# Carrying the conv residual of the next batch into the tail of the current batch's expert loop, with PSUM banks and output semaphores renumbered

A Trainium2 kernel in raw Bass, reviewed for correctness before it was run.

## The reference

~~~python
import numpy as np
import jax
import jax.numpy as jnp
def _softmax(x, axis=-1):
    return jax.nn.softmax(x, axis=axis)
def _gelu(x):
    return jax.nn.gelu(x, approximate=True)
def _silu(x):
    return jax.nn.silu(x)
def _sigmoid(x):
    return jax.nn.sigmoid(x)
def _layernorm(x, axis=-1, eps=1e-05):
    m = jnp.mean(x, axis=axis, keepdims=True)
    v = jnp.var(x, axis=axis, keepdims=True)
    return (x - m) / jnp.sqrt(v + eps)
def _scatter_add(tgt, idx, src, axis=0):
    return tgt.at[idx].add(src)
def _segment_sum(src, seg, n):
    return jax.ops.segment_sum(src, seg, n)
kernel_name = 'mk_conv_attn_hybrid_d2_conv_nchw512_r2_37b21f'
def setup_inputs(seed: int=0):
    np.random.seed(seed)
    _w = jnp.asarray
    def _rec_inputs():
        import jax
        import jax.numpy as jnp
        _gk = jax.random.key(seed)
        x = -0.000125 + 0.9999 * jax.random.normal(jax.random.fold_in(_gk, 1), (16, 256, 32, 32), jnp.float32)
        return x
    x = _rec_inputs()
    def _L0_conv_setup():
        import jax, jax.numpy as jnp
        import numpy as np
        def conv1x1(x, W, b):
            return jnp.einsum('bchw,oc->bohw', x, W) + b[None, :, None, None]
        key = jax.random.key(seed)
        ks = jax.random.split(key, 10)
        B, C, H, W = (16, 256, 32, 32)
        c = C // 8
        s_in = 1.0 / np.sqrt(C)
        s_c = 1.0 / np.sqrt(c)
        return {'x': jax.random.normal(ks[0], (B, C, H, W), dtype=jnp.float32), 'Wq': jax.random.normal(ks[1], (c, C), dtype=jnp.float32) * s_in, 'bq': jax.random.normal(ks[2], (c,), dtype=jnp.float32) * 0.01, 'Wk': jax.random.normal(ks[3], (c, C), dtype=jnp.float32) * s_in, 'bk': jax.random.normal(ks[4], (c,), dtype=jnp.float32) * 0.01, 'Wv': jax.random.normal(ks[5], (c, C), dtype=jnp.float32) * s_in, 'bv': jax.random.normal(ks[6], (c,), dtype=jnp.float32) * 0.01, 'Wo': jax.random.normal(ks[7], (C, c), dtype=jnp.float32) * s_c, 'bo': jax.random.normal(ks[8], (C,), dtype=jnp.float32) * 0.01, 'gamma': jax.random.uniform(ks[9], (1,), dtype=jnp.float32)}
    _L0_conv_all = _L0_conv_setup()
    _L0_conv_in = {k: v for k, v in _L0_conv_all.items() if k in ('Wq', 'bq', 'Wk', 'bk', 'Wv', 'bv', 'Wo', 'bo', 'gamma')}
    del _L0_conv_all
    def _L1_attn_setup():
        import jax, jax.numpy as jnp
        import numpy as np
        B, S, D = (2, 1024, 256)
        H = 8
        G = 4
        LAMBDA_INIT = 0.2
        EPS = 1e-05
        key = jax.random.key(seed)
        ks = jax.random.split(key, 16)
        n = jax.random.normal
        return {'x': n(ks[0], (B, S, D), jnp.float32), 'K1_w': n(ks[1], (D, D), jnp.float32) * 0.02, 'K1_b': n(ks[2], (D,), jnp.float32) * 0.02, 'Q1_w': n(ks[3], (D, D), jnp.float32) * 0.02, 'K2_w': n(ks[4], (D, D), jnp.float32) * 0.02, 'K2_b': n(ks[5], (D,), jnp.float32) * 0.02, 'Q2_w': n(ks[6], (D, D), jnp.float32) * 0.02, 'V_w': n(ks[7], (D, D), jnp.float32) * 0.02, 'lambda_q1': n(ks[8], (H, 1), jnp.float32), 'lambda_k1': n(ks[9], (H, 1), jnp.float32), 'lambda_q2': n(ks[10], (H, 1), jnp.float32), 'lambda_k2': n(ks[11], (H, 1), jnp.float32), 'gn_w': jnp.ones((D,), jnp.float32), 'gn_b': jnp.zeros((D,), jnp.float32), 'out_w': n(ks[12], (D, D), jnp.float32) * 0.02, 'out_b': n(ks[13], (D,), jnp.float32) * 0.02}
    _L1_attn_all = _L1_attn_setup()
    _L1_attn_in = {k: v for k, v in _L1_attn_all.items() if k in ('K1_w', 'K1_b', 'Q1_w', 'K2_w', 'K2_b', 'Q2_w', 'V_w', 'lambda_q1', 'lambda_k1', 'lambda_q2', 'lambda_k2', 'gn_w', 'gn_b', 'out_w', 'out_b')}
    del _L1_attn_all
    def _L1_ffn_setup():
        import jax, jax.numpy as jnp
        import numpy as np
        B, T, D = (4, 512, 256)
        E, TOP_K, H = (8, 2, 128)
        key = jax.random.key(seed)
        ks = jax.random.split(key, 8)
        s = 0.02
        return {'x': jax.random.normal(ks[0], (B, T, D), dtype=jnp.float32), 'router': jax.random.normal(ks[1], (D, E), dtype=jnp.float32) * s, 'shared_gate': jax.random.normal(ks[2], (D, H), dtype=jnp.float32) * s, 'shared_up': jax.random.normal(ks[3], (D, H), dtype=jnp.float32) * s, 'shared_down': jax.random.normal(ks[4], (H, D), dtype=jnp.float32) * s, 'W_gate': jax.random.normal(ks[5], (E, D, H), dtype=jnp.float32) * s, 'W_up': jax.random.normal(ks[6], (E, D, H), dtype=jnp.float32) * s, 'W_down': jax.random.normal(ks[7], (E, H, D), dtype=jnp.float32) * s}
    _L1_ffn_all = _L1_ffn_setup()
    _L1_ffn_in = {k: v for k, v in _L1_ffn_all.items() if k in ('router', 'shared_gate', 'shared_up', 'shared_down', 'W_gate', 'W_up', 'W_down')}
    del _L1_ffn_all
    return {'x': x, 'L0_conv_Wq': _L0_conv_in['Wq'], 'L0_conv_bq': _L0_conv_in['bq'], 'L0_conv_Wk': _L0_conv_in['Wk'], 'L0_conv_bk': _L0_conv_in['bk'], 'L0_conv_Wv': _L0_conv_in['Wv'], 'L0_conv_bv': _L0_conv_in['bv'], 'L0_conv_Wo': _L0_conv_in['Wo'], 'L0_conv_bo': _L0_conv_in['bo'], 'L0_conv_gamma': _L0_conv_in['gamma'], 'L1_attn_K1_w': _L1_attn_in['K1_w'], 'L1_attn_K1_b': _L1_attn_in['K1_b'], 'L1_attn_Q1_w': _L1_attn_in['Q1_w'], 'L1_attn_K2_w': _L1_attn_in['K2_w'], 'L1_attn_K2_b': _L1_attn_in['K2_b'], 'L1_attn_Q2_w': _L1_attn_in['Q2_w'], 'L1_attn_V_w': _L1_attn_in['V_w'], 'L1_attn_lambda_q1': _L1_attn_in['lambda_q1'], 'L1_attn_lambda_k1': _L1_attn_in['lambda_k1'], 'L1_attn_lambda_q2': _L1_attn_in['lambda_q2'], 'L1_attn_lambda_k2': _L1_attn_in['lambda_k2'], 'L1_attn_gn_w': _L1_attn_in['gn_w'], 'L1_attn_gn_b': _L1_attn_in['gn_b'], 'L1_attn_out_w': _L1_attn_in['out_w'], 'L1_attn_out_b': _L1_attn_in['out_b'], 'L1_ffn_router': _L1_ffn_in['router'], 'L1_ffn_shared_gate': _L1_ffn_in['shared_gate'], 'L1_ffn_shared_up': _L1_ffn_in['shared_up'], 'L1_ffn_shared_down': _L1_ffn_in['shared_down'], 'L1_ffn_W_gate': _L1_ffn_in['W_gate'], 'L1_ffn_W_up': _L1_ffn_in['W_up'], 'L1_ffn_W_down': _L1_ffn_in['W_down']}
def reference(x, L0_conv_Wq, L0_conv_bq, L0_conv_Wk, L0_conv_bk, L0_conv_Wv, L0_conv_bv, L0_conv_Wo, L0_conv_bo, L0_conv_gamma, L1_attn_K1_w, L1_attn_K1_b, L1_attn_Q1_w, L1_attn_K2_w, L1_attn_K2_b, L1_attn_Q2_w, L1_attn_V_w, L1_attn_lambda_q1, L1_attn_lambda_k1, L1_attn_lambda_q2, L1_attn_lambda_k2, L1_attn_gn_w, L1_attn_gn_b, L1_attn_out_w, L1_attn_out_b, L1_ffn_router, L1_ffn_shared_gate, L1_ffn_shared_up, L1_ffn_shared_down, L1_ffn_W_gate, L1_ffn_W_up, L1_ffn_W_down):
    import jax
    import jax.numpy as jnp
    def _L0_conv_ref(x, Wq, bq, Wk, bk, Wv, bv, Wo, bo, gamma):
        import jax, jax.numpy as jnp
        import numpy as np
        def conv1x1(x, W, b):
            return jnp.einsum('bchw,oc->bohw', x, W) + b[None, :, None, None]
        B, C, H, W = x.shape
        c = Wq.shape[0]
        N = H * W
        queries = conv1x1(x, Wq, bq).reshape(B, c, N)
        keys = conv1x1(x, Wk, bk).reshape(B, N, c)
        attn = jax.nn.softmax(jnp.einsum('bcn,bnd->bcd', queries, keys), axis=-1)
        values = conv1x1(x, Wv, bv).reshape(B, c, N)
        out = jnp.einsum('bcd,bdn->bcn', attn, values).reshape(B, c, H, W)
        out = conv1x1(out, Wo, bo)
        return out * gamma + x
    def _L1_attn_ref(x, K1_w, K1_b, Q1_w, K2_w, K2_b, Q2_w, V_w, lambda_q1, lambda_k1, lambda_q2, lambda_k2, gn_w, gn_b, out_w, out_b):
        import jax, jax.numpy as jnp
        import numpy as np
        B, S, D = (2, 1024, 256)
        H = 8
        G = 4
        LAMBDA_INIT = 0.2
        EPS = 1e-05
        b, s, d = x.shape
        hd = d // H
        def heads(t):
            return t.reshape(b, s, H, hd).transpose(0, 2, 1, 3)
        q1 = heads(x @ Q1_w.T)
        k1 = heads(x @ K1_w.T + K1_b)
        q2 = heads(x @ Q2_w.T)
        k2 = heads(x @ K2_w.T + K2_b)
        v = heads(x @ V_w.T)
        scale = hd ** 0.5
        a1 = jax.nn.softmax(jnp.einsum('bhqd,bhkd->bhqk', q1, k1) / scale, axis=-1)
        a2 = jax.nn.softmax(jnp.einsum('bhqd,bhkd->bhqk', q2, k2) / scale, axis=-1)
        lam = jnp.exp(lambda_q1 * lambda_k1) - jnp.exp(lambda_q2 * lambda_k2) + LAMBDA_INIT
        attn = a1 - lam.reshape(1, H, 1, 1) * a2
        o = jnp.einsum('bhqk,bhkd->bhqd', attn, v)
        o = o.transpose(0, 2, 1, 3).reshape(b, s, d)
        xc = o.transpose(0, 2, 1).reshape(b, G, d // G, s)
        mu = xc.mean(axis=(2, 3), keepdims=True)
        var = xc.var(axis=(2, 3), keepdims=True)
        xn = ((xc - mu) * jax.lax.rsqrt(var + EPS)).reshape(b, d, s)
        xn = xn * gn_w[None, :, None] + gn_b[None, :, None]
        y = xn.transpose(0, 2, 1) @ out_w.T + out_b
        return y
    def _L1_ffn_ref(x, router, shared_gate, shared_up, shared_down, W_gate, W_up, W_down):
        import jax, jax.numpy as jnp
        import numpy as np
        B, T, D = (4, 512, 256)
        E, TOP_K, H = (8, 2, 128)
        b, t, d = x.shape
        n = b * t
        x_flat = x.reshape(n, d)
        shared_out = jax.nn.silu(x_flat @ shared_gate) * (x_flat @ shared_up) @ shared_down
        probs = jax.nn.softmax(x_flat @ router, axis=-1)
        topk_scores, topk_idx = jax.lax.top_k(probs, TOP_K)
        combine = jnp.zeros((n, E), dtype=x.dtype)
        combine = combine.at[jnp.arange(n)[:, None], topk_idx].set(topk_scores)
        gate = jax.nn.silu(jnp.einsum('nd,edh->enh', x_flat, W_gate))
        up = jnp.einsum('nd,edh->enh', x_flat, W_up)
        y = jnp.einsum('enh,ehd->end', gate * up, W_down)
        routed_out = jnp.einsum('ne,end->nd', combine, y)
        return (shared_out + routed_out).reshape(b, t, d)
    def _gn(v, G=32, eps=1e-05):
        B_, C_, H_, W_ = v.shape
        g = v.reshape(B_, G, C_ // G, H_, W_)
        m = jnp.mean(g, axis=(2, 3, 4), keepdims=True)
        s = jnp.var(g, axis=(2, 3, 4), keepdims=True)
        return ((g - m) / jnp.sqrt(s + eps)).reshape(v.shape)
    def _ln_c(v, eps=1e-06):
        m = jnp.mean(v, axis=1, keepdims=True)
        s = jnp.var(v, axis=1, keepdims=True)
        return (v - m) / jnp.sqrt(s + eps)
    def _ln_t(v, eps=1e-05):
        m = jnp.mean(v, axis=-1, keepdims=True)
        s = jnp.var(v, axis=-1, keepdims=True)
        return (v - m) / jnp.sqrt(s + eps)
    def _to_tokens(v):
        B_, C_, H_, W_ = v.shape
        return v.reshape(B_, C_, H_ * W_).transpose(0, 2, 1)
    def _from_tokens(t, like):
        B_, C_, H_, W_ = like.shape
        return t.transpose(0, 2, 1).reshape(B_, C_, H_, W_)
    x = _L0_conv_ref(x, L0_conv_Wq, L0_conv_bq, L0_conv_Wk, L0_conv_bk, L0_conv_Wv, L0_conv_bv, L0_conv_Wo, L0_conv_bo, L0_conv_gamma)
    t = _to_tokens(x)
    t = t + _L1_attn_ref(_ln_t(t), L1_attn_K1_w, L1_attn_K1_b, L1_attn_Q1_w, L1_attn_K2_w, L1_attn_K2_b, L1_attn_Q2_w, L1_attn_V_w, L1_attn_lambda_q1, L1_attn_lambda_k1, L1_attn_lambda_q2, L1_attn_lambda_k2, L1_attn_gn_w, L1_attn_gn_b, L1_attn_out_w, L1_attn_out_b)
    t = t + _L1_ffn_ref(_ln_t(t), L1_ffn_router, L1_ffn_shared_gate, L1_ffn_shared_up, L1_ffn_shared_down, L1_ffn_W_gate, L1_ffn_W_up, L1_ffn_W_down)
    x = _from_tokens(t, x)
    return x
_drawn_inputs = setup_inputs
def setup_inputs(seed=0):
    import zlib
    import numpy as np
    out = dict(_drawn_inputs(seed))
    spreads = {'L1_attn_gn_w': (1.0, 0.2), 'L1_attn_gn_b': (0.0, 0.318)}
    factors = {'L0_conv_bq': 2.896,
     'L0_conv_bk': 8.0,
     'L1_attn_K1_b': 8.0,
     'L1_attn_K2_b': 8.0,
     'L1_attn_out_b': 3.146,
     'L1_ffn_router': 8.0,
     'L1_ffn_shared_gate': 5.525,
     'L1_ffn_shared_up': 5.416,
     'L1_ffn_shared_down': 5.456,
     'L1_ffn_W_gate': 8.0,
     'L1_ffn_W_up': 8.0,
     'L1_ffn_W_down': 8.0}
    for name, (base, spread) in spreads.items():
        noise = np.random.default_rng([zlib.crc32(name.encode()), seed]).standard_normal(out[name].shape)
        drawn = base * np.exp(spread * noise) if base else spread * noise
        out[name] = jnp.asarray(drawn.astype(out[name].dtype))
    for name, factor in factors.items():
        out[name] = (out[name] * factor).astype(out[name].dtype)
    return out
~~~

## The kernel before

This version passed the check below.

Parts that the change does not touch are left out, as marked.

~~~python
from contextlib import ExitStack
import numpy as np
import concourse.bass as bass
from concourse import mybir
F32 = mybir.dt.float32
F32R = mybir.dt.float32r
ACT = mybir.ActivationFunctionType
ALU = mybir.AluOpType
AX = mybir.AxisListType
P = 128
B, C, N = 16, 256, 1024
CT = C // P
NT = N // P
HALF = 512
NH = N // HALF
CR = 32
NR = N // P
HEADS, HD = 8, 32
UNITS = 2 * HEADS
SCALE = float(HD) ** -0.5
E, HID = 8, 128
NE = E + 1
CQ = 256
AUX = 96
KS = AUX + 2
NST, NP, NS = 4, 4, 2
PAIRS = NT // 2
SUMMED = UNITS * PAIRS - 1
LN_EPS = 1e-5
W_QK = 0
W_V = W_QK + 4 * CT * C
W_O = W_V + CT * C
W_R = W_O + CT * C
W_GU = W_R + CT * E
W_SEL = W_GU + NE * 2 * CT * HID
W_SPLIT = W_SEL + E
F_QKV = 0
F_DOWN = F_QKV + CT * 3 * CR
F_WO = F_DOWN + NE * C
F_ID = F_WO + C
F_BLK = F_ID + P
F_IDX = F_BLK + P
F_VEC = F_IDX + NT * E
(V_BVK, V_BO, V_GAM, V_K1B, V_K2B, V_GNW, V_GNB, V_OUTB, V_LAM, V_BQ) = (
    0, 1, 3, 4, 6, 8, 10, 12, 14, 46)
F_ALL = F_VEC + V_BQ + CR
AHEAD = NT + 5
PROJ_UNIT = 5
# ... lines 49 to 61 left out
BEFORE, BESIDE = ring_order()
RING = BEFORE + [item for place in sorted(BESIDE) for item in BESIDE[place]]
RING_AT = {item: n for n, item in enumerate(RING)}
SLOT_USES = [len(range(s, UNITS, NST)) for s in range(NST)]
STACK_DMAS, AUX_DMAS = 5, 2
DVE_STEPS = 144
def build(nc, x, w_split, w_full, out):
    ctx = ExitStack()
    with ctx:
        def sb(name, shape, dt=F32):
            return ctx.enter_context(nc.sbuf_tensor(name, shape, dt))
        def sem(name):
            return ctx.enter_context(nc.semaphore(name))
# ... lines 75 to 112 left out
        ps = ctx.enter_context(nc.psum_tensor("psum", [P, 8, HALF], F32))
# ... lines 114 to 152 left out
        def _(sp):
            sp.dma_start(wf[:, :], w_full).then_inc(full_in, 16)
            sp.dma_start(flat[:, 0:W_SPLIT], w_split).then_inc(raw_in, 16)
            sp.dma_start(xin[:, :, :], x[0].rearrange("(t p) n -> p t n", p=P)).then_inc(x_in, 16)
            def load_keys(n):
                sp.wait_ge(vk_ready, n * NH + NH)
                sp.dma_start(kt_sb.rearrange("p r c -> p (r c)"), vk_sb[CR:2 * CR, :]
                             .rearrange("p (a n) -> p a n", a=4)).then_inc(kt_in, 16)
            load_keys(0)
            def batch(b, following):
                def load_stack(u):
# ... lines 164 to 170 left out
                    for t, parts in ((2 * m, q_parts), (2 * m + 1, k_parts)):
                        if u % 8 < 2:
                            last = 3 if u == 9 else t
                            sp.wait_ge(ring_free, b * len(RING) + RING_AT["proj", 4 * (u // 8) + last] + 1)
                        elif u >= NST and t == 2 * m:
                            sp.wait_ge(pv_done, b * UNITS * NT + (u - NST + 1) * NT)
                        for dst, src in parts:
                            sp.dma_start(dst, src).then_inc(stack_in[s], 16)
                def load_aux(u):
                    sp.wait_ge(ring_free, b * len(RING) + RING_AT["turn", u] + 1)
                    for part in range(2):
                        sp.dma_start(stack[AUX + part:AUX + part + 1, u % NST, 0, :].bitcast(F32)
                                     .rearrange("p (t n) -> p t n", t=NT),
                                     mrow[:, u % 2, part, :].bitcast(F32)).then_inc(aux_in[u % NST], 16)
                def save_head(h):
                    sp.wait_ge(oh_ready, b * HEADS + h + 1)
                    for c in range(4):
                        sp.dma_start(ocm[HD * (h % 4):HD * (h % 4) + HD, h // 4, c * CQ:(c + 1) * CQ],
                                     oh[HD * c:HD * c + HD, h % 2, :]).then_inc(o_in[h % 2], 16)
                for u in (0, 1, 2, 3):
                    load_stack(u)
                load_aux(0)
                for u in range(UNITS):
                    if u and u - 1 + NST < UNITS:
                        load_stack(u - 1 + NST)
                    if u + 1 < UNITS:
                        load_aux(u + 1)
                    if u % 2 == 0 and u:
                        save_head(u // 2 - 1)
                save_head(HEADS - 1)
                sp.wait_ge(on_lo, b * NH * CT + NH * CT)
                sp.dma_start(xin[:, :, :], x[following].rearrange("(t p) n -> p t n", p=P)).then_inc(x_in, 16)
                load_keys(b + 1)
                for half in range(NH):
                    sp.wait_ge(f_out, b * NH * CT + NH * CT + CT * (half + 1))
                    cols = slice(half * HALF, (half + 1) * HALF)
                    sp.dma_start(out[b].rearrange("(t p) n -> p t n", p=P)[:, :, cols],
                                 last_out if half else res[:, :, cols]).then_inc(y_out[half], 16)
            with sp.Fori(0, B - 1) as b:
                batch(b, b + 1)
            batch(B - 1, B - 1)
            for half in range(NH):
                sp.wait_ge(y_out[half], (B + 1) * 16)
        @block.gpsimd
        def _(pool):
            nc.gpsimd.memset(ones[:, :], 1.0).then_inc(filled, 1)
            pool.wait_ge(filled, 1)
            nc.gpsimd.memset(stack[AUX:P, :, :, :].bitcast(F32), 1.0).then_inc(filled, 1)
            with pool.Fori(0, B) as b:
                for n in range(SUMMED):
                    pool.wait_ge(p_ready, b * 2 * UNITS * NT + 4 * (n + 1))
                    if n >= NS:
                        pool.wait_ge(ones_done, b * UNITS * PAIRS + n - NS + 1)
                    nc.gpsimd.tensor_tensor(psums[:, n % NS, :], probs[:, 2 * n % NP, :],
                                            probs[:, (2 * n + 1) % NP, :], ALU.add).then_inc(pair_ready, 1)
        @block.scalar
        def _(act):
# ... lines 228 to 232 left out
            def conv_vk(n, half):
                act.wait_ge(vk_full, n * NH + half + 1)
                nc.scalar.activation(vk_sb[:, half * HALF:(half + 1) * HALF], ps[0:2 * CR, 2 + 2 * half, :],
                                     ACT.Identity, bias=vec(V_BVK, rows=2 * CR)).then_inc(vk_ready, 1)
            def conv_exp(n):
                act.wait_ge(a_max, n + 1)
                nc.scalar.activation(at_sb[:, 0, :], ps[0:CR, 7, 0:CR], ACT.Exp, bias=conv_small(0),
                                     accum_out=conv_small(1)).then_inc(a_exp, 1)
            act.wait_ge(setup, 4)
            conv_vk(0, 0)
            conv_vk(0, 1)
            conv_exp(0)
            with act.Fori(0, B) as b:
                def layer_norm(i):
                    act.wait_ge(t_var, b * 2 + i + 1)
                    nc.scalar.activation(small[:, 64:72], small[:, 56:64], ACT.Sqrt).then_inc(t_sd, 1)
                    act.wait_ge(t_rs, b * 2 + i + 1)
                    for k in range(2):
                        for tt in (2 * k, 2 * k + 1):
                            last = nc.scalar.activation(
                                xt[:, tt, :], ps[:, 4 + k, (tt % 2) * C:(tt % 2 + 1) * C], ACT.Identity,
                                bias=small[:, 80 + tt:81 + tt], scale=small[:, 72 + tt:73 + tt])
                        last.then_inc(n_act, 1)
                    if i == 1:
                        conv_vk(b + 1, 0)
                    for k in range(4):
                        act.wait_ge(back_full, b * 8 + 4 * i + k + 1)
                        cols = slice((k // 2) * HALF, (k // 2 + 1) * HALF)
                        nc.scalar.activation(xh[:, k % 2, cols], ps[:, k, :], ACT.Copy).then_inc(back_hi, 1)
                layer_norm(0)
                def project(n):
                    g, t = divmod(n, 4)
                    act.wait_ge(ring_full, b * len(RING) + RING_AT["proj", n] + 1)
# ... lines 266 to 269 left out
                    else:
                        ins = nc.scalar.activation(dst, src, ACT.Identity,
                                                   bias=vec((V_K1B, V_K2B)[t // 2] + g))
                    ins.then_inc(proj_hi, 1)
                act.wait_ge(y_out[1], b * 16 + 16)
                for t in range(4):
                    project(t)
# ... lines 277 to 304 left out
                for half in range(NH):
                    cols = slice(half * HALF, (half + 1) * HALF)
                    for t in range(CT):
                        nc.scalar.activation(xh[:, t, cols], ocm[:, t, cols], ACT.Identity, scale=small[:, 106 + t:107 + t],
                                             bias=small[:, 108 + t:109 + t]).then_inc(on_hi, 1)
                layer_norm(1)
                act.wait_ge(r_z, b + 1)
                nc.scalar.activation(route[:, 1, :], route[:, 0, :], ACT.Exp).then_inc(r_exp, 1)
                for i in range(NH * NE):
                    if i == 1:
                        act.wait_ge(cb_full, b + 1)
                        nc.scalar.activation(comb_t[0:E, :], ps[0:E, 0:2, :].rearrange("p h n -> p (h n)"),
                                             ACT.Copy).then_inc(cb_hi, 1)
                        conv_vk(b + 1, 1)
                    if i == NE + 1:
                        conv_exp(b + 1)
                    act.wait_ge(f_full, b * NH * NE + i + 1)
                    if i >= 2:
                        act.wait_ge(f_hid, b * NH * NE + i - 1)
                    nc.scalar.activation(th[:, i % 2, :], ps[:, 2 + 3 * (i % 2), :], ACT.Tanh,
                                         scale=0.5).then_inc(f_th, 1)
        @block.vector
        def _(dve):
            v = nc.vector
            dve.wait_ge(full_in, 16)
            lam = wf[:, F_VEC + V_LAM:F_VEC + V_LAM + 32].rearrange("p (m a h) -> p m a h", m=2, a=2)
            for m in range(2):
                v.tensor_tensor(small[:, 8 * m:8 * m + 8], lam[:, m, 0, :], lam[:, m, 1, :],
                                ALU.mult).then_inc(setup_step, 1)
            v.tensor_scalar(gbo[:, :], vec(V_BO, 2), vec(V_GAM), None, ALU.mult).then_inc(setup, 1)
            dve.wait_ge(setup_step, 3)
            v.tensor_tensor(small[:, 40:48], small[:, 24:32], small[:, 16:24], ALU.subtract).then_inc(setup_step, 1)
            dve.wait_ge(setup_step, 4)
            v.tensor_scalar(nlam[:, :], small[:, 40:48], -0.2, None, ALU.add).then_inc(setup, 1)
            dve.wait_ge(setup, 3)
            v.tensor_tensor(wl[:, :], flat[:, 0:W_SEL], wh[:, 0:W_SEL], ALU.subtract).then_inc(setup, 1)
            dve.wait_ge(setup, 4)
            v.memset(small[:, 0:1], 0.0).then_inc(f_out, NH * CT)
            for half in range(NH):
                v.memset(small[:, 1 + half:2 + half], 0.0).then_inc(y_out[half], 16)
            def conv_q(n):
                dve.wait_ge(q_full, n + 1)
                v.tensor_tensor(qt_sb, ps[:, 1, 0:NR * CR].rearrange("p (r c) -> p r c", r=NR),
                                vec(V_BQ, CR).unsqueeze(1).broadcast_to([P, NR, CR]), ALU.add).then_inc(q_ready, 1)
            def conv_max(n):
                dve.wait_ge(a_full, n + 1)
                v.tensor_reduce(conv_small(0), ps[0:CR, 7, 0:CR], AX.X, ALU.max, negate=True).then_inc(a_max, 1)
            def conv_probs(n):
                dve.wait_ge(a_exp, n + 1)
                v.reciprocal(conv_small(2), conv_small(1)).then_inc(a_rec, 1)
                dve.wait_ge(a_rec, n + 1)
                v.tensor_scalar(at_sb[:, 1:5, :], at_sb[:, 0:1, :].broadcast_to([CR, 4, CR]), conv_small(2),
                                None, ALU.mult).then_inc(a_ready, 1)
            def conv_wo(n):
                dve.wait_ge(a2_full, n + 1)
                v.tensor_scalar(a2_sb, ps[0:CR, 7, 0:C], vec(V_GAM, rows=CR), None, ALU.mult).then_inc(a2_ready, 1)
            conv_q(0)
            conv_max(0)
            conv_probs(0)
            conv_wo(0)
            with dve.Fori(0, B) as b:
                taken = [0]
                def link(ins):
                    taken[0] += 1
                    ins.then_inc(step, 1)
                    dve.wait_ge(step, b * DVE_STEPS + taken[0])
                dve.wait_ge(y_out[0], b * 16 + 16)
                for k in range(4):
                    t, cols = k % 2, slice((k // 2) * HALF, (k // 2 + 1) * HALF)
                    dve.wait_ge(c_full, b * 4 + 1 + k)
                    v.scalar_tensor_tensor(res[:, t, cols], ps[:, k, :], gbo[:, t:t + 1], xin[:, t, cols],
                                           ALU.add, ALU.add).then_inc(x_used, 1)
                def layer_norm(i):
                    for k in range(4):
                        dve.wait_ge(t_full, b * 8 + 4 * i + k + 1)
                        for tt in (2 * k, 2 * k + 1):
                            v.bn_stats(small[:, 112 + 6 * (tt % 8):118 + 6 * (tt % 8)],
                                       ps[:, 4 + k, (tt % 2) * C:(tt % 2 + 1) * C]).then_inc(step, 1)
                            taken[0] += 1
                    dve.wait_ge(step, b * DVE_STEPS + taken[0])
                    even, odd = small[:, 113:160:6], small[:, 116:160:6]
                    link(v.tensor_tensor(small[:, 40:48], even, odd, ALU.add))
                    v.tensor_tensor(small[:, 48:56], small[:, 114:160:6], small[:, 117:160:6],
                                    ALU.add).then_inc(step, 1)
                    taken[0] += 1
                    link(v.tensor_tensor(small[:, 88:96], even, odd, ALU.subtract))
                    link(v.scalar_tensor_tensor(small[:, 88:96], small[:, 88:96], 0.25, small[:, 88:96],
                                                ALU.mult, ALU.mult))
                    link(v.tensor_scalar(small[:, 48:56], small[:, 48:56], 1.0 / C, LN_EPS, ALU.mult, ALU.add))
                    v.tensor_tensor(small[:, 56:64], small[:, 48:56], small[:, 88:96], ALU.add).then_inc(t_var, 1)
                    dve.wait_ge(t_sd, b * 2 + i + 1)
                    link(v.reciprocal(small[:, 72:80], small[:, 64:72]))
                    v.scalar_tensor_tensor(small[:, 80:88], small[:, 40:48], -0.5, small[:, 72:80],
                                           ALU.mult, ALU.mult).then_inc(t_rs, 1)
                    dve.wait_ge(t_rs, b * 2 + i + 1)
                    for k in range(2, 4):
                        for tt in (2 * k, 2 * k + 1):
                            last = v.tensor_scalar(xt[:, tt, :], ps[:, 4 + k, (tt % 2) * C:(tt % 2 + 1) * C],
                                                   small[:, 72 + tt:73 + tt], small[:, 80 + tt:81 + tt],
                                                   ALU.mult, ALU.add)
                        last.then_inc(n_dve, 1)
                    if i == 1:
                        conv_q(b + 1)
                    for k in range(4):
                        cols = slice((k // 2) * HALF, (k // 2 + 1) * HALF)
                        dve.wait_ge(back_hi, b * 8 + 4 * i + k + 1)
                        v.tensor_tensor(xl[:, k % 2, cols], ps[:, k, :], xh[:, k % 2, cols],
                                        ALU.subtract).then_inc(back_lo, 1)
                layer_norm(0)
                def ring_step(item):
# ... lines 415 to 417 left out
                    if item[0] == "proj":
# ... lines 419 to 422 left out
                        v.scalar_tensor_tensor(dst, flat_in, SCALE if t % 2 == 0 else bias, hi,
                                               ALU.mult if t % 2 == 0 else ALU.add,
                                               ALU.subtract).then_inc(ring_free, 1)
                    elif item[0] == "score":
                        _, u, q = item
                        v.tensor_reduce(nm[:, u % 2, q:q + 1], flat_in, AX.X, ALU.max,
                                        negate=True).then_inc(ring_free, 1)
                    else:
                        u = item[1]
# ... lines 432 to 438 left out
                def sum_recips(u, part):
# ... lines 440 to 443 left out
                    taken[0] += 1
                    v.reciprocal(rec[:, cols], ps[:, 6 + u % 2, CQ + cols.start:CQ + cols.stop]).then_inc(step, 1)
                def head_out(u):
                    h, bank = u // 2, 6 + u % 2
                    dve.wait_ge(step, b * DVE_STEPS + taken[0])
                    if u % 2 == 0:
                        if h >= 2:
                            dve.wait_ge(o_in[h % 2], (b * (HEADS // 2) + h // 2) * 4 * 16)
                        v.tensor_tensor(oh[:, h % 2, :], ps[:, bank, 0:CQ], rec[:, :], ALU.mult).then_inc(o_free, 1)
                    else:
                        v.scalar_tensor_tensor(ot[:, :], ps[:, bank, 0:CQ], nlam[:, h:h + 1], rec[:, :],
                                               ALU.mult, ALU.mult).then_inc(o_free, 1)
                        dve.wait_ge(o_free, b * UNITS + u + 1)
                        v.tensor_tensor(oh[:, h % 2, :], oh[:, h % 2, :], ot[:, :], ALU.add).then_inc(oh_ready, 1)
                        dve.wait_ge(oh_ready, b * HEADS + h + 1)
                        v.bn_stats(small[:, 112 + 6 * h:118 + 6 * h], oh[:, h % 2, :]).then_inc(step, 1)
                        taken[0] += 1
                for item in BEFORE:
                    ring_step(item)
                for u in range(UNITS + 1):
                    for kt in range(NT):
# ... lines 465 to 468 left out
                        if u and kt == 5:
                            head_out(u - 1)
                dve.wait_ge(step, b * DVE_STEPS + taken[0])
                means = small[:, 113:160:3]
                v.tensor_copy(small[:, 0:16], means).then_inc(step, 1)
                taken[0] += 1
                link(v.tensor_tensor(small[:, 40:56], means, means, ALU.mult))
                link(v.scalar_tensor_tensor(small[:, 16:32], small[:, 114:160:3], 2.0 / CQ, small[:, 40:56],
                                            ALU.mult, ALU.add))
                v.tensor_reduce(small[:, 88:96], small[:, 0:32].rearrange("p (a n) -> p a n", n=4), AX.X,
                                ALU.add).then_inc(g_stat, 1)
                dve.wait_ge(g_full, b + 1)
                groups = ps[:, 0, 0:8].rearrange("p (a s) -> p a s", s=2)
                for side in range(2):
                    rows = slice(64 * side, 64 * side + 64)
                    v.tensor_copy(small[rows, 96:100], groups[rows, :, side]).then_inc(step, 1)
                    taken[0] += 1
                dve.wait_ge(step, b * DVE_STEPS + taken[0])
                link(v.tensor_tensor(small[:, 100:102], small[:, 96:98], small[:, 96:98], ALU.mult))
                link(v.tensor_tensor(small[:, 100:102], small[:, 98:100], small[:, 100:102], ALU.subtract))
                v.tensor_scalar(small[:, 102:104], small[:, 100:102], LN_EPS, None, ALU.add).then_inc(g_var, 1)
                dve.wait_ge(g_sd, b + 1)
                link(v.reciprocal(small[:, 106:108], small[:, 104:106]))
# ... lines 492 to 497 left out
                for half in range(NH):
                    cols = slice(half * HALF, (half + 1) * HALF)
                    for t in range(CT):
                        v.tensor_scalar(on_sb[:, t, cols], ocm[:, t, cols], small[:, 106 + t:107 + t],
                                        small[:, 108 + t:109 + t], ALU.mult, ALU.add).then_inc(on_ready, 1)
                    for t in range(CT):
                        dve.wait_ge(on_ready, b * NH * CT + half * CT + t + 1)
# ... lines 505 to 507 left out
                for k in range(4):
                    t, cols = k % 2, slice((k // 2) * HALF, (k // 2 + 1) * HALF)
                    dve.wait_ge(y1_full, b * 4 + k + 1)
                    v.scalar_tensor_tensor(res[:, t, cols], ps[:, k, :], vec(V_OUTB + t), res[:, t, cols],
                                           ALU.add, ALU.add).then_inc(y1_ready, 1)
                layer_norm(1)
                def r3(i):
# ... lines 515 to 521 left out
                link(v.tensor_reduce(small[:, 0:8], lg, AX.X, ALU.max, negate=True))
                v.tensor_tensor(r3(0), lg, wide8(0), ALU.add).then_inc(r_z, 1)
                dve.wait_ge(r_exp, b + 1)
                link(v.tensor_reduce(small[:, 0:8], r3(1), AX.X, ALU.add))
# ... lines 526 to 529 left out
                for rank in range(2):
# ... lines 531 to 535 left out
                    if rank == 0:
                        link(v.scalar_tensor_tensor(r3(4), r3(2), -2.0, r3(0), ALU.mult, ALU.add))
                        source = 4
                link(v.tensor_tensor(r3(2), r3(2), r3(3), ALU.add))
                v.tensor_tensor(r3(5), r3(2), r3(0), ALU.mult).then_inc(r_comb, 1)
                for i in range(NH * NE):
                    half, e = divmod(i, NE)
                    if i == 1:
                        dve.wait_ge(cb_hi, b + 1)
                        v.tensor_tensor(comb_t[32:32 + E, :], ps[0:E, 0:2, :].rearrange("p h n -> p (h n)"),
                                        comb_t[0:E, :], ALU.subtract).then_inc(cb_lo, 1)
                    if i == NE + 1:
                        conv_max(b + 1)
                        conv_probs(b + 1)
                    if i == NE + 2:
                        conv_wo(b + 1)
                    bank = 2 + 3 * (i % 2)
                    dve.wait_ge(f_th, b * NH * NE + i + 1)
                    if i:
                        dve.wait_ge(f_hid, b * NH * NE + i)
                    link(v.scalar_tensor_tensor(gu, th[:, i % 2, :], 1.0, ps[:, bank, :], ALU.add, ALU.mult))
                    if i >= 2:
                        dve.wait_ge(f_down, b * NH * NE + i - 1)
                    if e == 0:
                        v.scalar_tensor_tensor(hid[:, i % 2, :], gu, 0.5, ps[:, bank + 1, :],
                                               ALU.mult, ALU.mult).then_inc(f_hid, 1)
                    else:
                        link(v.tensor_tensor(guu, gu, ps[:, bank + 1, :], ALU.mult))
                        v.tensor_tensor(hid[:, i % 2, :], guu, ps[:, bank + 2, :], ALU.mult).then_inc(f_hid, 1)
                    if e == NE - 1:
                        dve.wait_ge(f_down, b * NH * NE + i + 1)
                        for t in range(CT):
                            cols = slice(half * HALF, (half + 1) * HALF)
                            v.tensor_tensor(last_out[:, t, :] if half else res[:, t, cols], ps[:, t, :],
                                            res[:, t, cols], ALU.add).then_inc(f_out, 1)
                assert taken[0] == DVE_STEPS, taken[0]
        @block.tensor
        def _(pe):
            mm = nc.tensor.matmul
            def split_mm(dst, w, wn, act_cols, first=True, last=True):
                n, ins = 0, None
                for kt in range(CT):
                    for wt, xx in ((wh, xh), (wl, xh), (wh, xl)):
                        ins = mm(dst, wt[:, w + kt * wn[0]:w + kt * wn[0] + wn[1]], xx[:, kt, act_cols],
                                 start=(first and n == 0), stop=(last and n == 3 * CT - 1))
                        n += 1
                return ins
            pe.wait_ge(full_in, 16)
            pe.wait_ge(setup, 4)
            pe.wait_ge(filled, 2)
            wqvk = wf[:, F_QKV:F_QKV + CT * 3 * CR].rearrange("p (t w) -> p t w", t=CT)
            def conv_q(n):
                pe.wait_ge(x_in, n * 16 + 16)
                xq = xin[:, :, :].rearrange("p t (m r) -> p t r m", r=NR)
                for r in range(NR):
                    for kt in range(CT):
                        last = mm(ps[:, 1, r * CR:(r + 1) * CR], xq[:, kt, r, :], wqvk[:, kt, 0:CR],
                                  start=(kt == 0), stop=(kt == CT - 1))
                last.then_inc(q_full, 1)
            def conv_vk(half):
                for kt in range(CT):
                    last = mm(ps[0:2 * CR, 2 + 2 * half, :], wqvk[:, kt, CR:3 * CR],
                              xin[:, kt, half * HALF:(half + 1) * HALF], start=(kt == 0), stop=(kt == CT - 1))
                last.then_inc(vk_full, 1)
            def conv_scores(n):
                pe.wait_ge(q_ready, n + 1)
                pe.wait_ge(kt_in, n * 16 + 16)
                for r in range(NR):
                    last = mm(ps[0:CR, 7, 0:CR], qt_sb[:, r, :], kt_sb[:, r, :], start=(r == 0), stop=(r == NR - 1))
                last.then_inc(a_full, 1)
            def conv_wo(n):
                pe.wait_ge(a_ready, n + 1)
                mm(ps[:, 7, 0:C], at_sb[:, 1:5, :].rearrange("p a c -> p (a c)"), wf[0:CR, F_WO:F_WO + C],
                   start=True, stop=True).then_inc(a2_full, 1)
            conv_q(0)
            for half in range(NH):
                conv_vk(half)
            conv_scores(0)
            conv_wo(0)
            with pe.Fori(0, B) as b:
                pe.wait_ge(f_out, b * NH * CT + NH * CT)
                pe.wait_ge(a2_ready, b + 1)
                for k in range(4):
                    mm(ps[:, k, :], a2_sb[:, (k % 2) * P:(k % 2 + 1) * P],
                       vk_sb[0:CR, (k // 2) * HALF:(k // 2 + 1) * HALF], start=True, stop=True).then_inc(c_full, 1)
                def layer_norm(i):
                    for tt in range(NT):
                        if tt % 4 == 0:
                            pe.wait_ge((x_used, y1_ready)[i], b * 4 + tt // 2 + 2)
                        for ct in range(CT):
                            last = nc.tensor.transpose(ps[:, 4 + tt // 2, (tt % 2) * C + ct * P:(tt % 2) * C + ct * P + P],
                                                       res[:, ct, tt * P:(tt + 1) * P], ident())
                        if tt % 2:
                            last.then_inc(t_full, 1)
                    if i == 1:
                        conv_q(b + 1)
                        conv_vk(0)
                    pe.wait_ge(n_act, b * 4 + 2 * i + 2)
                    pe.wait_ge(n_dve, b * 4 + 2 * i + 2)
                    for k in range(4):
                        if i and k == 1:
                            pe.wait_ge(q_ready, b + 2)
                        if i and k == 2:
                            pe.wait_ge(vk_ready, b * NH + NH + 1)
                        for q in range(4):
                            tt = 4 * (k // 2) + q
                            last = nc.tensor.transpose(ps[:, k, q * P:(q + 1) * P],
                                                       xt[:, tt, (k % 2) * P:(k % 2 + 1) * P], ident())
                        last.then_inc(back_full, 1)
                layer_norm(0)
                def ring_step(item):
# ... lines 647 to 650 left out
                    if item[0] == "proj":
                        g, t = divmod(item[1], 4)
                        for half in range(NH):
                            if item[1] == 0:
                                pe.wait_ge(back_lo, b * 8 + 2 * half + 2)
                            last = split_mm(slot[:, half, :], W_QK + t * CT * C + g * P, (C, P),
                                            slice(half * HALF, (half + 1) * HALF))
                    elif item[0] == "score":
                        _, u, q = item
# ... lines 660 to 680 left out
                def add_up(n):
# ... lines 682 to 687 left out
                    last.then_inc(ones_done, 1)
                def values(tt):
                    n = 0
                    for kt in range(CT):
# ... lines 692 to 702 left out
                for u in range(UNITS):
                    s = u % NST
                    pe.wait_ge(aux_in[s], (b * SLOT_USES[s] + u // NST + 1) * AUX_DMAS * 16)
                    for kt in range(NT):
                        k = u * NT + kt
                        for half in range(NH):
                            if k >= 1:
                                pe.wait_ge(p_ready, b * 2 * UNITS * NT + 2 * k + half - 1)
                            mm(ps[:, 4 + half, :], stack[0:KS, s, 1, kt * P:(kt + 1) * P],
                               stack[0:KS, s, 0, half * HALF:(half + 1) * HALF], start=True,
                               stop=True).then_inc(st_full, 1)
                        for item in BESIDE[u, kt]:
                            ring_step(item)
# ... lines 716 to 720 left out
                for kt in (NT - 2, NT - 1):
                    for c in range(4):
                        last = mm(ps[HD * c:HD * c + HD, 7, CQ:2 * CQ], ones[:, :],
                                  probs[:, kt % NP, c * CQ:(c + 1) * CQ], start=False,
                                  stop=(kt == NT - 1), skip_group_check=True)
                last.then_inc(ones_done, 1)
                pe.wait_ge(g_stat, b + 1)
                mm(ps[:, 0, 0:8], wf[:, F_BLK:F_BLK + P], small[:, 88:96], start=True, stop=True).then_inc(g_full, 1)
                for k in range(4):
                    half = k // 2
                    pe.wait_ge(on_lo, b * NH * CT + CT * half + CT)
                    split_mm(ps[:, k, :], W_O + (k % 2) * P, (C, P),
                             slice(half * HALF, (half + 1) * HALF)).then_inc(y1_full, 1)
                layer_norm(1)
                for half in range(NH):
                    pe.wait_ge(back_lo, b * 8 + 4 + 2 * half + 2)
                    last = split_mm(ps[:, half, :], W_R, (E, P), slice(half * HALF, (half + 1) * HALF))
                last.then_inc(r_full, 1)
                pe.wait_ge(r_rows, b + 1)
                nc.tensor.transpose(ps[:, 0, 0:P], lrow[:, 0:P], ident())
                for tt in range(1, NT):
                    last = nc.tensor.transpose(ps[:, 0, tt * E:(tt + 1) * E], lrow[0:E, tt * P:(tt + 1) * P],
                                               wf[0:E, F_ID:F_ID + E])
                last.then_inc(r_full, 1)
                def down(i):
                    half, e = divmod(i, NE)
                    pe.wait_ge(f_hid, b * NH * NE + i + 1)
                    if e == 0 and half:
                        pe.wait_ge(f_out, b * NH * CT + NH * CT + CT * half)
                    for t in range(CT):
                        last = mm(ps[:, t, :], wf[:, F_DOWN + e * C + t * P:F_DOWN + e * C + (t + 1) * P],
                                  hid[:, i % 2, :], start=(e == 0), stop=(e == NE - 1))
                    last.then_inc(f_down, 1)
                for i in range(NH * NE):
                    half, e = divmod(i, NE)
                    cols = slice(half * HALF, (half + 1) * HALF)
                    if i == 2:
                        pe.wait_ge(vk_ready, b * NH + 2 * NH)
                    if i == NE + 1:
                        conv_scores(b + 1)
                    if i >= 2:
                        pe.wait_ge(f_hid, b * NH * NE + i - 1)
                    bank = 2 + 3 * (i % 2)
                    for part in range(2):
                        last = split_mm(ps[:, bank + part, :], W_GU + (2 * e + part) * CT * HID, (HID, HID), cols)
                    if i == 1:
                        pe.wait_ge(r_comb, b + 1)
                        for tt in range(NT):
                            last = nc.tensor.transpose(ps[0:E, tt // 4, (tt % 4) * P:(tt % 4 + 1) * P],
                                                       route[:, 5, tt * E:(tt + 1) * E], ident())
                        last.then_inc(cb_full, 1)
                        conv_vk(1)
                        pe.wait_ge(cb_lo, b + 1)
                    if i == NE + 2:
                        pe.wait_ge(a2_ready, b + 2)
                    if e:
                        last = mm(ps[:, bank + 2, :], wh[:, W_SEL + e - 1:W_SEL + e].broadcast_to([P, P]), comb_t[:, cols],
                                  start=True, stop=True)
                    last.then_inc(f_full, 1)
                    if i == NE + 1:
                        conv_wo(b + 1)
                    if i:
                        down(i - 1)
                down(NH * NE - 1)
def kernel(**inputs):
    import concourse.bacc as bacc
    from concourse.bass_utils import run_bass_kernel_spmd
    a = {k: np.asarray(v) for k, v in inputs.items()}
    def by_rows(w):
        return w.reshape(CT, P, -1).transpose(1, 0, 2).reshape(P, -1)
    def spread(vec):
        return np.broadcast_to(vec.reshape(1, -1), (P, vec.size))
    def column(vec):
        return vec.reshape(-1, P).T
    def pad(w):
        return np.concatenate([w, np.zeros((P - w.shape[0], w.shape[1]), np.float32)])
    L0, L1, L2 = "L0_conv_", "L1_attn_", "L1_ffn_"
# ... lines 798 to 809 left out
    idx = np.tile(E - np.arange(E, dtype=np.float32), (P, NT))
# ... lines 811 to 820 left out
    args = [nc.dram_tensor(k, w.shape, mybir.dt.from_np(w.dtype), kind="ExternalInput").ap()
            for k, w in arrays.items()]
    out = nc.dram_tensor("y_dram", (B, C, N), F32, kind="ExternalOutput").ap()
# ... lines 824 to 827 left out
~~~

## The change

The last conv product and the residual add used to open each batch, after all of the previous batch's output adds. The change computes them for batch 0 before the loop and for batch b+1 at the end of batch b, so they overlap the last expert step. The conv product moves to banks 2 to 5, and the layer norms' forward transposes fill banks 6, 7, 4, 5, so the first two need not wait for the second residual half. `f_out` and `y_out[0]` lose their seed increments and their waits are rebased.

~~~diff
--- before.py
+++ after.py
@@ -201,17 +201,17 @@
                 sp.wait_ge(on_lo, b * NH * CT + NH * CT)
                 sp.dma_start(xin[:, :, :], x[following].rearrange("(t p) n -> p t n", p=P)).then_inc(x_in, 16)
                 load_keys(b + 1)
                 for half in range(NH):
-                    sp.wait_ge(f_out, b * NH * CT + NH * CT + CT * (half + 1))
+                    sp.wait_ge(f_out, b * NH * CT + CT * (half + 1))
                     cols = slice(half * HALF, (half + 1) * HALF)
                     sp.dma_start(out[b].rearrange("(t p) n -> p t n", p=P)[:, :, cols],
                                  last_out if half else res[:, :, cols]).then_inc(y_out[half], 16)
             with sp.Fori(0, B - 1) as b:
                 batch(b, b + 1)
             batch(B - 1, B - 1)
-            for half in range(NH):
-                sp.wait_ge(y_out[half], (B + 1) * 16)
+            sp.wait_ge(y_out[0], B * 16)
+            sp.wait_ge(y_out[1], (B + 1) * 16)
         @block.gpsimd
         def _(pool):
             nc.gpsimd.memset(ones[:, :], 1.0).then_inc(filled, 1)
             pool.wait_ge(filled, 1)
@@ -249,9 +249,9 @@
                     act.wait_ge(t_rs, b * 2 + i + 1)
                     for k in range(2):
                         for tt in (2 * k, 2 * k + 1):
                             last = nc.scalar.activation(
-                                xt[:, tt, :], ps[:, 4 + k, (tt % 2) * C:(tt % 2 + 1) * C], ACT.Identity,
+                                xt[:, tt, :], ps[:, 6 + k, (tt % 2) * C:(tt % 2 + 1) * C], ACT.Identity,
                                 bias=small[:, 80 + tt:81 + tt], scale=small[:, 72 + tt:73 + tt])
                         last.then_inc(n_act, 1)
                     if i == 1:
                         conv_vk(b + 1, 0)
@@ -338,11 +338,9 @@
             v.tensor_scalar(nlam[:, :], small[:, 40:48], -0.2, None, ALU.add).then_inc(setup, 1)
             dve.wait_ge(setup, 3)
             v.tensor_tensor(wl[:, :], flat[:, 0:W_SEL], wh[:, 0:W_SEL], ALU.subtract).then_inc(setup, 1)
             dve.wait_ge(setup, 4)
-            v.memset(small[:, 0:1], 0.0).then_inc(f_out, NH * CT)
-            for half in range(NH):
-                v.memset(small[:, 1 + half:2 + half], 0.0).then_inc(y_out[half], 16)
+            v.memset(small[:, 0:1], 0.0).then_inc(y_out[1], 16)
             def conv_q(n):
                 dve.wait_ge(q_full, n + 1)
                 v.tensor_tensor(qt_sb, ps[:, 1, 0:NR * CR].rearrange("p (r c) -> p r c", r=NR),
                                 vec(V_BQ, CR).unsqueeze(1).broadcast_to([P, NR, CR]), ALU.add).then_inc(q_ready, 1)
@@ -357,30 +355,33 @@
                                 None, ALU.mult).then_inc(a_ready, 1)
             def conv_wo(n):
                 dve.wait_ge(a2_full, n + 1)
                 v.tensor_scalar(a2_sb, ps[0:CR, 7, 0:C], vec(V_GAM, rows=CR), None, ALU.mult).then_inc(a2_ready, 1)
+            def residual(n, half):
+                cols = slice(half * HALF, (half + 1) * HALF)
+                for t in range(CT):
+                    k = CT * half + t
+                    dve.wait_ge(c_full, n * 4 + 1 + k)
+                    v.scalar_tensor_tensor(res[:, t, cols], ps[:, 2 + k, :], gbo[:, t:t + 1], xin[:, t, cols],
+                                           ALU.add, ALU.add).then_inc(x_used, 1)
             conv_q(0)
             conv_max(0)
             conv_probs(0)
             conv_wo(0)
+            for half in range(NH):
+                residual(0, half)
             with dve.Fori(0, B) as b:
                 taken = [0]
                 def link(ins):
                     taken[0] += 1
                     ins.then_inc(step, 1)
                     dve.wait_ge(step, b * DVE_STEPS + taken[0])
-                dve.wait_ge(y_out[0], b * 16 + 16)
-                for k in range(4):
-                    t, cols = k % 2, slice((k // 2) * HALF, (k // 2 + 1) * HALF)
-                    dve.wait_ge(c_full, b * 4 + 1 + k)
-                    v.scalar_tensor_tensor(res[:, t, cols], ps[:, k, :], gbo[:, t:t + 1], xin[:, t, cols],
-                                           ALU.add, ALU.add).then_inc(x_used, 1)
                 def layer_norm(i):
                     for k in range(4):
                         dve.wait_ge(t_full, b * 8 + 4 * i + k + 1)
                         for tt in (2 * k, 2 * k + 1):
                             v.bn_stats(small[:, 112 + 6 * (tt % 8):118 + 6 * (tt % 8)],
-                                       ps[:, 4 + k, (tt % 2) * C:(tt % 2 + 1) * C]).then_inc(step, 1)
+                                       ps[:, 4 + (k + 2) % 4, (tt % 2) * C:(tt % 2 + 1) * C]).then_inc(step, 1)
                             taken[0] += 1
                     dve.wait_ge(step, b * DVE_STEPS + taken[0])
                     even, odd = small[:, 113:160:6], small[:, 116:160:6]
                     link(v.tensor_tensor(small[:, 40:48], even, odd, ALU.add))
@@ -398,9 +399,9 @@
                                            ALU.mult, ALU.mult).then_inc(t_rs, 1)
                     dve.wait_ge(t_rs, b * 2 + i + 1)
                     for k in range(2, 4):
                         for tt in (2 * k, 2 * k + 1):
-                            last = v.tensor_scalar(xt[:, tt, :], ps[:, 4 + k, (tt % 2) * C:(tt % 2 + 1) * C],
+                            last = v.tensor_scalar(xt[:, tt, :], ps[:, 2 + k, (tt % 2) * C:(tt % 2 + 1) * C],
                                                    small[:, 72 + tt:73 + tt], small[:, 80 + tt:81 + tt],
                                                    ALU.mult, ALU.add)
                         last.then_inc(n_dve, 1)
                     if i == 1:
@@ -561,14 +562,18 @@
                                                ALU.mult, ALU.mult).then_inc(f_hid, 1)
                     else:
                         link(v.tensor_tensor(guu, gu, ps[:, bank + 1, :], ALU.mult))
                         v.tensor_tensor(hid[:, i % 2, :], guu, ps[:, bank + 2, :], ALU.mult).then_inc(f_hid, 1)
+                    if i == NH * NE - 1:
+                        dve.wait_ge(y_out[0], b * 16 + 16)
+                        residual(b + 1, 0)
                     if e == NE - 1:
                         dve.wait_ge(f_down, b * NH * NE + i + 1)
                         for t in range(CT):
                             cols = slice(half * HALF, (half + 1) * HALF)
                             v.tensor_tensor(last_out[:, t, :] if half else res[:, t, cols], ps[:, t, :],
                                             res[:, t, cols], ALU.add).then_inc(f_out, 1)
+                residual(b + 1, 1)
                 assert taken[0] == DVE_STEPS, taken[0]
         @block.tensor
         def _(pe):
             mm = nc.tensor.matmul
@@ -606,25 +611,26 @@
             def conv_wo(n):
                 pe.wait_ge(a_ready, n + 1)
                 mm(ps[:, 7, 0:C], at_sb[:, 1:5, :].rearrange("p a c -> p (a c)"), wf[0:CR, F_WO:F_WO + C],
                    start=True, stop=True).then_inc(a2_full, 1)
+            def conv_last(k):
+                mm(ps[:, 2 + k, :], a2_sb[:, (k % 2) * P:(k % 2 + 1) * P],
+                   vk_sb[0:CR, (k // 2) * HALF:(k // 2 + 1) * HALF], start=True, stop=True).then_inc(c_full, 1)
             conv_q(0)
             for half in range(NH):
                 conv_vk(half)
             conv_scores(0)
             conv_wo(0)
+            pe.wait_ge(a2_ready, 1)
+            for k in range(4):
+                conv_last(k)
             with pe.Fori(0, B) as b:
-                pe.wait_ge(f_out, b * NH * CT + NH * CT)
-                pe.wait_ge(a2_ready, b + 1)
-                for k in range(4):
-                    mm(ps[:, k, :], a2_sb[:, (k % 2) * P:(k % 2 + 1) * P],
-                       vk_sb[0:CR, (k // 2) * HALF:(k // 2 + 1) * HALF], start=True, stop=True).then_inc(c_full, 1)
                 def layer_norm(i):
                     for tt in range(NT):
                         if tt % 4 == 0:
                             pe.wait_ge((x_used, y1_ready)[i], b * 4 + tt // 2 + 2)
                         for ct in range(CT):
-                            last = nc.tensor.transpose(ps[:, 4 + tt // 2, (tt % 2) * C + ct * P:(tt % 2) * C + ct * P + P],
+                            last = nc.tensor.transpose(ps[:, 4 + (tt // 2 + 2) % 4, (tt % 2) * C + ct * P:(tt % 2) * C + ct * P + P],
                                                        res[:, ct, tt * P:(tt + 1) * P], ident())
                         if tt % 2:
                             last.then_inc(t_full, 1)
                     if i == 1:
@@ -745,9 +751,9 @@
                 def down(i):
                     half, e = divmod(i, NE)
                     pe.wait_ge(f_hid, b * NH * NE + i + 1)
                     if e == 0 and half:
-                        pe.wait_ge(f_out, b * NH * CT + NH * CT + CT * half)
+                        pe.wait_ge(f_out, b * NH * CT + CT)
                     for t in range(CT):
                         last = mm(ps[:, t, :], wf[:, F_DOWN + e * C + t * P:F_DOWN + e * C + (t + 1) * P],
                                   hid[:, i % 2, :], start=(e == 0), stop=(e == NE - 1))
                     last.then_inc(f_down, 1)
@@ -780,9 +786,13 @@
                     if i == NE + 1:
                         conv_wo(b + 1)
                     if i:
                         down(i - 1)
+                pe.wait_ge(f_hid, b * NH * NE + NH * NE - 1)
+                for k in range(3):
+                    conv_last(k)
                 down(NH * NE - 1)
+                conv_last(3)
 def kernel(**inputs):
     import concourse.bacc as bacc
     from concourse.bass_utils import run_bass_kernel_spmd
     a = {k: np.asarray(v) for k, v in inputs.items()}
~~~

## The check

The check is the build for the chip, then a run in the instruction-level simulator with its race detector on. The run must end, and the outputs must be finite and agree with the reference within bounds. The ways it can end:

A. it passes
B. a data race: two accesses to the same memory (SBUF, PSUM or DRAM) that nothing orders, a PSUM bank conflict among them
C. a semaphore race: a wait that different increments can meet, or an increment or clear that is not ordered with a wait and can change what the wait sees
D. deadlock or hang: instructions wait on each other for ever, whether the build finds the cycle, the simulator stops, or the run times out
E. NaN or inf turns up in an output or on the way
F. wrong values: finite, but they differ from the reference by more than the check allows
G. a read of memory that was never written or still holds another tile's data, or an access out of bounds
H. the build refuses the kernel: no space, an operand or instruction that the hardware rules do not allow, or a check of the builder such as low-precision accumulation
I. the chip stops the program with an error

## The review, before the run

**PSUM, tail of a batch.** Expert step i uses banks 2–4 when even and 5–7 when odd.
- PE waits `f_hid >= b*18 + 17` before `conv_last(0..2)`. Step 16 is then finished on ACT (tanh of bank 2) and on DVE, so banks 2, 3, 4 are free.
- `conv_last(3)` writes bank 5 after `down(17)`, which waited for `f_hid` 18. Step 17's reads of banks 5–7 are done.
- `down` accumulates in banks 0 and 1, so no bank is shared with an open group.

**PSUM, layer norm.** `4 + (tt // 2 + 2) % 4` gives 6, 7, 4, 5.
- `bn_stats` uses the same map. ACT's k = 0, 1 read 6 and 7; DVE's k = 2, 3 read 4 and 5. All agree.
- At tt = 0, PE waits `x_used >= 4b+2`, and banks 6 and 7 are already free. At tt = 4 it waits `4b+4`, so the residual reads of banks 4 and 5 are over.
- The back transposes overwrite banks 0–3 after `n_dve`. That increment follows the `f_out` adds and the residuals in DVE order, which replaces the removed `f_out` wait.
- For i = 1, `g_stat` and the earlier `p_ready` waits still cover banks 4–7.

**Before the loop.** `conv_vk` used banks 2 and 4. PE's `kt_in` wait follows the key load, which waited for both `vk_ready` counts, so ACT has read both banks. Bank 7 is covered by `a2_ready >= 1`.

**Operands.**
- `a2_sb` for b+1 is covered by `a2_ready >= b+2` at i = 11, and `vk_sb` by `vk_ready >= 2b+4` at i = 2. Both are next overwritten only after later PE work signals `ring_full`.
- `xin` reaches DVE through `x_in`, PE and `c_full`. Its next load waits for `on_lo`, which is later in DVE order.

**Semaphores.**
- `f_out` starts at 0 and gains 4 per batch. SP waits for 4b+2 and 4b+4, PE for 4b+2.
- `y_out[0]` has only DMA increments: DVE waits for 16(b+1), SP finally for 256.
- `y_out[1]` keeps its seed of 16: ACT waits for 16b+16, SP finally for 272.
- `c_full` and `x_used` reach 4(b+1) for batch b. The extra batch-16 residual is harmless, since `xin` was reloaded from x[15]. `residual` does not touch `taken`, so `DVE_STEPS` holds.

**Deadlock.** The half-0 store needs only `f_out` 4b+2, from i = 8, and its earlier SP waits are met by i = 1. DVE's wait on `y_out[0]` at i = 17 can therefore end. `residual(b+1, 0)` needs `conv_last(0)` and `(1)`, which need `f_hid` 17. `down(17)` needs `f_hid` 18, already signalled. No cycle.

**`res` reuse.** Half 0 is rewritten only after its store, through `y_out[0]`. The half-1 adds read the other columns. Half 1 goes out through `last_out`, so its store does not read `res`.

**Least trust.** `residual(b+1, 1)` overwrites `res[:, t, HALF:]` right after DVE's own `f_out` adds read it. The old path ordered these through PE's `f_out` wait; now nothing waits on `f_out`, and `c_full` does not imply it. This is a write after a read on one in-order engine, with another add between the t = 0 pair. The Trainium skill's VectorE page measures stale data for a same-engine read after a write, a different hazard; here the earlier instruction streams its reads first. The author does self-wait on `f_hid` before reusing `gu`, so a strict detector could object.

Shapes, dtypes and arithmetic are unchanged, and no new memory is read unwritten.

A 0.71, B 0.17, C 0.03, D 0.03, E 0.01, F 0.03, G 0.01, H 0.01, I 0.00

Forecast: A

## The result

The version failed with a data race.

~~~text
RaceCondition: Single-core race (core 0)
WRITE(residual) without proper synchronization with prior op READ(residual) which is DVE instruction #403, but this WRITE is only synchronized with DVE instructions through #400.
Prior Instruction I-4431 : DVE TensorTensor wait:S[ffn_down]>=R[DVE_tmp_4407] out=[dt.float32@stage_set+3072:[[8192, 128], [1, 512]]] in=[dt.float32@psum_set:[[4096, 128], [1, 512]], dt.float32@residual_set+512:[[2048, 128], [1, 512]]] op=AluOpType.add  update:S[ffn_out]++1
Current Instruction I-4436 : DVE TensorScalarPtr wait:S[conv_filled]>=R[DVE_tmp_4433] out=[dt.float32@residual_set+512:[[2048, 128], [1, 512]]] in=[dt.float32@psum_set+2048:[[4096, 128], [1, 512]], dt.float32@gamma_bo_set:[[2, 128], [1, 1]], dt.float32@x_tile_set+512:[[2048, 128], [1, 512]]] op0=AluOpType.add reverse0=False op1=AluOpType.add reverse1=False apply_transpose=False is_tensor_scalar_addr=False is_scalar_tensor_tensor=True is_tensor_tensor_scan=False negate_second_output=False  update:S[x_used]++1
~~~

## The repair

A later version passed the same check. Against the failing version:

~~~diff
--- before.py
+++ after.py
@@ -566,18 +566,19 @@
                     if i == NH * NE - 1:
                         dve.wait_ge(y_out[0], b * 16 + 16)
                         residual(b + 1, 0)
                     if e == NE - 1:
                         dve.wait_ge(f_down, b * NH * NE + i + 1)
                         for t in range(CT):
                             cols = slice(half * HALF, (half + 1) * HALF)
                             v.tensor_tensor(last_out[:, t, :] if half else res[:, t, cols], ps[:, t, :],
                                             res[:, t, cols], ALU.add).then_inc(f_out, 1)
+                dve.wait_ge(f_out, b * NH * CT + NH * CT)
                 residual(b + 1, 1)
                 assert taken[0] == DVE_STEPS, taken[0]
         @block.tensor
         def _(pe):
             mm = nc.tensor.matmul
             def split_mm(dst, w, wn, act_cols, first=True, last=True):
                 n, ins = 0, None
                 for kt in range(CT):
                     for wt, xx in ((wh, xh), (wl, xh), (wh, xl)):
~~~

## Why

**What the two instructions are.** The prior instruction I-4431 is a TensorTensor add that reads bank 0 (`psum_set` with no offset) and `residual_set+512`. It writes `stage_set+3072` and increments `ffn_out`. That is the t = 0 output add of the second half: `v.tensor_tensor(last_out[:, t, :] if half else res[:, t, cols], ps[:, t, :], res[:, t, cols], ALU.add).then_inc(f_out, 1)`. It reads `res[:, 0, 512:1024]`.

The current instruction I-4436 writes `residual_set+512` from `psum_set+2048`. 2048 / 512 is bank 4, and `ps[:, 2 + k, :]` is bank 4 for k = 2, so half = 1 and t = 0. Its wait value is in a register, so it is `residual(b + 1, 1)` inside the loop, not the copy before the loop. It overwrites the bytes that the add reads.

**Why nothing orders them.** The write's only new wait is `dve.wait_ge(c_full, n * 4 + 1 + k)` with n = b+1 and k = 2. PE raises that count in `conv_last(2)`, in this order:

1. wait `f_hid` for 18b + 17
2. `conv_last(0)`, `conv_last(1)`, `conv_last(2)`
3. `down(NH * NE - 1)`
4. `conv_last(3)`

The adds need `f_down` from step 3. The count for k = 2 is therefore raised before the adds can begin and says nothing of them.

The best ordering DVE has is its earlier wait on `f_down`. PE's `down(17)` waited for the 18th `f_hid` of the batch, so this covers DVE up to the last `hid` write.

Counting DVE compute instructions from there fits the message:

- #400: the `hid` write
- #401 and #402: `residual(b + 1, 0)`
- #403: the t = 0 add

The "through #400" and "#403" are the tool's. Naming #400 as the `hid` write is this count, which takes waits as attached to instructions, as the printed ones are.

**How it was ordered before.** The old loop began with `pe.wait_ge(f_out, b * NH * CT + NH * CT)` ahead of the conv products. With the seed of 4, that meant all adds of earlier batches. The ordering then ran from `f_out` to PE to `c_full` to the residual write. The change let the products run without waiting for the adds and removed that wait, so the chain was lost.

**The repair.** It is one line, `dve.wait_ge(f_out, b * NH * CT + NH * CT)`, before `residual(b + 1, 1)`. `f_out` has no seed now and gains 4 per batch, so 4b + 4 means that all four adds of batch b have completed. That covers t = 0 and t = 1; the t = 1 add and the t = 1 residual write form the same pair. The increments come from instructions that stand earlier in DVE's own order, so the wait adds no cycle, and the later version passed. It puts a real completion wait between reader and writer, so it is a cure and not a way of hiding the report. The diff has no unrelated lines.

**Half 0** was already safe. `dve.wait_ge(y_out[0], b * 16 + 16)` waits for a store that itself waited for `f_out` 4b + 2.

**Not settled.** The message does not name the trip. The run stopped at this report, so whether the failing version would have given right values is not shown.

## On a chip

Nothing shown settles harm on a chip. The VectorE page measures stale data for a same-engine read after a write with no semaphore and says that one intervening DVE op removes it; it measures no write after a read between two instructions, and here one other DVE instruction stands between each read and its overwrite. Harm looks unlikely on that basis, but only the checker's objection is demonstrated.

## The review in hindsight

The review found the exact place and the lost chain, then chose A. Under least trust it says that `residual(b+1, 1)` "overwrites `res[:, t, HALF:]` right after DVE's own `f_out` adds read it" and that `c_full` does not imply the adds. The step that went wrong is what it drew from "This is a write after a read on one in-order engine, with another add between the t = 0 pair." The statement is true, but the review took program order on DVE as enough for a check whose race detector is on, and gave B only 0.17.

The code argued the other way. At each expert step after the first, DVE runs `dve.wait_ge(f_hid, b * NH * NE + i)` before it writes `gu`. When the previous step had e == 0, the reader of `gu` was DVE's own `hid` write, so this is a same-engine wait for a write after a read. The review cited that wait and still discounted it.

The words "now nothing waits on `f_out`" are also too broad. SP's stores and `down` still wait on it; what was missing was a path from the last adds back to DVE before the overwrite.

## What to carry to other kernels

When work moves from the start of the next trip to the end of this one, list every ordering that its old position carried through another engine, including the paths that come back to the same engine. Here the removed PE wait on `f_out` was the only thing that ordered DVE's second-half adds before DVE's overwrite of that half of `res`.

The race detector in this check refused a write after a read on VectorE because no semaphore chain covered the read, even with another instruction between them. Work out the last instruction that the write's waits and the engine's earlier waits imply, and compare it with the last reader.
